# A change to a kernel

A Trainium2 kernel in raw Bass. Each change is traced through the code before it is run; then its result is given, and at the end why.

## The inputs

From the reference program:

~~~python
kernel_name = 'mk_gnn_resnorm_d1_gnn_r8_b1df4f'
_drawn_inputs = setup_inputs
def setup_inputs(seed: int=0):
    np.random.seed(seed)
    _w = jnp.asarray
    def _rec_inputs():
        import jax
        import jax.numpy as jnp
        _gk = jax.random.key(seed)
        x = -0.0005121 + 1.001 * jax.random.normal(jax.random.fold_in(_gk, 1), (6250, 64), jnp.float32)
        src = jax.random.randint(jax.random.fold_in(_gk, 2), (200000,), 0, 6250, jnp.int32)
        dst = jnp.minimum((6250 * jax.random.uniform(jax.random.fold_in(_gk, 3), (200000,)) ** 2.0).astype(jnp.int32), 49999)
        _o = jnp.argsort(dst, stable=True)
        src = src[_o]
        dst = dst[_o]
        edge_attr_64 = -6.74381e-05 + 0.999835 * jax.random.normal(jax.random.fold_in(_gk, 11), (200000, 64), jnp.float32)
        return (x, src, dst, edge_attr_64)
    x, src, dst, edge_attr_64 = _rec_inputs()
    def _L0_gnn_setup():
        import jax, jax.numpy as jnp
        import numpy as np
        N_NODES = 6250
        N_EDGES = 156250
        D_NODE = 64
        D_EDGE = 64
        M_OUT = 64
        U_OUT = 64
        key = jax.random.key(seed)
        k1, k2, k3, k4, k5, k6 = jax.random.split(key, 6)
        H = jax.random.normal(k1, (N_NODES, D_NODE), dtype=jnp.float32)
        Xe = jax.random.normal(k2, (N_EDGES, D_EDGE), dtype=jnp.float32)
        id_Xe = jax.random.randint(k3, (2, N_EDGES), 0, N_NODES, dtype=jnp.int64)
        M_W = jax.random.normal(k4, (M_OUT, D_NODE + D_EDGE), dtype=jnp.float32) * 0.05
        M_b = jnp.zeros((M_OUT,), dtype=jnp.float32)
        U_W = jax.random.normal(k5, (U_OUT, D_NODE + M_OUT), dtype=jnp.float32) * 0.05
        U_b = jnp.zeros((U_OUT,), dtype=jnp.float32)
        return {'H': H, 'Xe': Xe, 'id_Xe': id_Xe, 'M_W': M_W, 'M_b': M_b, 'U_W': U_W, 'U_b': U_b}
    _L0_gnn_all = _L0_gnn_setup()
    _L0_gnn_in = {k: v for k, v in _L0_gnn_all.items() if k in ('M_W', 'M_b', 'U_W', 'U_b')}
    del _L0_gnn_all
    return {'x': x, 'src': src, 'dst': dst, 'edge_attr_64': edge_attr_64, 'L0_gnn_M_W': _L0_gnn_in['M_W'], 'L0_gnn_M_b': _L0_gnn_in['M_b'], 'L0_gnn_U_W': _L0_gnn_in['U_W'], 'L0_gnn_U_b': _L0_gnn_in['U_b']}
def setup_inputs(seed=0):
    import zlib
    import numpy as np
    out = dict(_drawn_inputs(seed))
    spreads = {'L0_gnn_M_b': (0.0, 0.1), 'L0_gnn_U_b': (0.0, 0.1)}
    factors = {}
    for name, (base, spread) in spreads.items():
        noise = np.random.default_rng([zlib.crc32(name.encode()), seed]).standard_normal(out[name].shape)
        drawn = base * np.exp(spread * noise) if base else spread * noise
        out[name] = jnp.asarray(drawn.astype(out[name].dtype))
    for name, factor in factors.items():
        out[name] = (out[name] * factor).astype(out[name].dtype)
    return out
~~~

## The kernel

This version passes the check below. Parts that the changes do not touch are left out, as marked.

~~~python
import numpy as np
import concourse.bass as bass
from concourse import mybir
from contextlib import ExitStack
def gnn_residual_layernorm_kernel(
    nc: bass.Bass,
    x: bass.AP,
    src: bass.AP,
    dst: bass.AP,
    edge_attr: bass.AP,
    M_W: bass.AP,
    M_b: bass.AP,
    U_W: bass.AP,
    U_b: bass.AP,
    out: bass.AP,
):
    fp32 = mybir.dt.float32
    bf16 = mybir.dt.bfloat16
    i32 = mybir.dt.int32
    i16 = mybir.dt.int16
    ALU = mybir.AluOpType
    ACT = mybir.ActivationFunctionType
    AX = mybir.AxisListType
    P = 128
    N, D = x.shape
    NE = src.shape[0]
    TILES = 8
    PAIRS = TILES // 2
    CHUNK = TILES * P
    NC = NE // CHUNK
    TAIL = NE - NC * CHUNK
    TW = TAIL // P
    TP = TAIL - TW * P
    TT = TW + 1
    TQ = -(-TT // 2)
    W = 128
    NW = -(-N // W)
    NFULL = N // W
    NLAST = N - NFULL * W
    WIN = 72
    NWIN = -(-N // WIN)
    assert N <= 32767 and P == 128
    X = 5
    RT = 6
    RUN = RT * P
    G = 6
    SLOTS = 3
    FB = 8
    XB = 4
    X_FIRST = NFULL // 2 // FB * FB
    LAG = 2
    EPS = 1e-5
    NB = NC - P
    NB0 = NB // 16 * 16
    assert 0 < TP and TT <= TILES and 0 < NB < P
    def picked_tiles(c):
        if not X <= c < NC:
            return []
        return [TILES - 2, TILES - 1] if c % 3 == 0 or c % 72 == 4 else [TILES - 1]
    ROWS_TILE = TILES - 2
    ROWS_EVERY = 9
    ROWS_AT_ONCE = 16
    row_chunks = [c for c in range(2 * ROWS_EVERY + 1, NC, ROWS_EVERY) if ROWS_TILE not in picked_tiles(c)]
    row_steps = {row_chunks[t] - s: (t, P - s * ROWS_AT_ONCE - ROWS_AT_ONCE)
                 for t in range(len(row_chunks)) for s in range(-(-P // ROWS_AT_ONCE))}
    assert ROWS_EVERY * ROWS_AT_ONCE >= P and len(row_chunks) == len(range(2 * ROWS_EVERY + 1, NC, ROWS_EVERY))
    def gathered_tiles(c):
        if c == NC:
            return list(range(TT))
        return [j for j in range(TILES)
                if j not in picked_tiles(c) and not (c in row_chunks and j == ROWS_TILE)]
    picks = [(c, j) for c in range(NC + 1) for j in picked_tiles(c)]
    picks_of = {c: [k for k, (d, j) in enumerate(picks) if d == c] for c in range(NC + 3)}
    def gathered_by(c):
        return 16 * sum(len(gathered_tiles(d)) for d in range(c % G, c + 1, G))
    def loaded_by(c):
        return sum(16 if d < X else 32 for d in range(c % SLOTS, c + 1, SLOTS))
    edge_whole = edge_attr[0:X * CHUNK, :].rearrange("(c p j) d -> c p (j d)", p=P, j=TILES)
    edge_rows = edge_attr[0:NC * CHUNK, :].rearrange("(c e) d -> c e d", e=CHUNK)
    edge_runs = edge_rows[:, 0:RUN, :].rearrange("c (p j) d -> c p (j d)", p=P)
    edge_ones = edge_rows[:, RUN:CHUNK, :].rearrange("c (t e) d -> c e t d", e=P)
    def first_chunks(edge_values):
        return edge_values[0:X * CHUNK].rearrange("(c p j) -> p c j", p=P, j=TILES)
    def chunk_rows(edge_values):
        return edge_values[0:NC * CHUNK].rearrange("(c n) -> c n", n=CHUNK)
    T0, T1 = NC * CHUNK, NC * CHUNK + TW * P
    def tail_parts(edge_values):
        return (edge_values[T0:T1].rearrange("(p j) -> p j", p=P),
                edge_values[T1:NE].rearrange("(p j) -> p j", p=TP))
    edge_tail = (edge_attr[T0:T1, :].rearrange("(p j) d -> p (j d)", p=P), edge_attr[T1:NE, :])
    src_chunks = src[0:NC * CHUNK].rearrange("(c a n) -> c a n", a=1, n=CHUNK)
    dst_tail_row = dst[T0:NE].rearrange("(c n) -> c n", c=1)
# ... lines 93 to 95 left out
    with ctx:
        def sb(name, shape, dt=fp32):
            return ctx.enter_context(nc.sbuf_tensor(name, shape, dt))
        def pb(name):
            return ctx.enter_context(nc.psum_tensor(name, [P, 512], fp32))
        Y_rows = nc.dram_tensor("Y_rows", [N, D], fp32, kind="Internal").ap()
        Y_blocks = Y_rows[0:NFULL * W, :].rearrange("(b p) d -> p b d", p=W)
        def sem(name):
            return ctx.enter_context(nc.semaphore(name))
        src_first = sb("src_first", [P, X, TILES], i32)
        dst_first = sb("dst_first", [P, X, TILES], i32)
        src_all = sb("src_all", [P, NC, TILES], i32)
        dst_all = sb("dst_all", [P, NC, TILES])
        src_last = sb("src_last", [P, TT], i32)
        dst_last = sb("dst_last", [P, TT], i32)
        gathered = [sb(f"gathered{u}", [P, TILES * D]) for u in range(G)]
        row_sources = sb("row_sources", [len(row_chunks), P], i32)
        row_tile = [sb(f"row_tile{u}", [P, D]) for u in range(2)]
        edges = [sb(f"edges{u}", [P, TILES * D]) for u in range(SLOTS)]
        edges_T = [sb(f"edges_T{u}", [P, PAIRS * P]) for u in range(SLOTS)]
        x_rows_T = sb("x_rows_T", [P, PAIRS * P])
        messages = [sb(f"messages{u}", [P, TILES * D]) for u in range(SLOTS)]
        onehot = [sb(f"onehot{u}", [P, TILES, WIN]) for u in range(SLOTS)]
        onehot_src = [sb(f"onehot_src{u}", [P, NW, P], bf16) for u in range(SLOTS)]
        src_spread = [sb(f"src_spread{u}", [P, 2 * P], i32) for u in range(SLOTS)]
        match = [sb(f"match{u}", [P, 2 * P], i16) for u in range(2)]
        XZ = sb("XZ", [P, NW * W + W])
        x_pairs_T = sb("x_pairs_T", [P, -(-NW // 2) * W])
        xb = sb("xb", [P, NW, D])
        Y = sb("Y", [P, NW, D])
# ... lines 126 to 131 left out
        ident = sb("ident", [P, P])
        count = sb("count", [P, WIN], i32)
        window_start = sb("window_start", [P, NWIN])
        window_start_i = sb("window_start_i", [P, NWIN], i32)
        block_start_i = sb("block_start_i", [P, NW], i32)
        ones = sb("ones", [1, P])
# ... lines 138 to 144 left out
        src_rows = [onehot_src[1][:, 8 * h:8 * h + 16, :].rearrange("p b e -> p (b e)").bitcast(i32)
                    for h in (0, 2)]
        dst_rows = [XZ[:, h * CHUNK:(h + 1) * CHUNK].bitcast(i32) for h in range(2)]
        src_float = [onehot_src[0][:, 16 * h:16 * h + 16, :].rearrange("p b e -> p (b e)").bitcast(fp32)
                     for h in range(2)]
        dst_float = [onehot_src[2][:, 16 * h:16 * h + 16, :].rearrange("p b e -> p (b e)").bitcast(fp32)
                     for h in range(2)]
        dst_tail = sb("dst_tail", [1, TAIL], i32)
        halves = [(0, P), (P, NB)]
        least = sb("least", [P, 3])
        most = sb("most", [P, 3])
        span = sb("span", [P, 3])
        base_row = sb("base_row", [1, 2 * P])
        base_i = sb("base_i", [1, 2 * P], i32)
        base = sb("base", [P, 2 * P])
        widest = sb("widest", [1, 1])
        spread = sb("spread", [1, 1], i32)
        update_T = [onehot[k][0:D, :, :].rearrange("p t w -> p (t w)")[:, 0:XB * W] for k in range(SLOTS)]
        total = sb("total", [P, NW])
        mean = sb("mean", [P, NW])
        var = sb("var", [P, NW])
        std = sb("std", [P, NW])
        eps_col = sb("eps_col", [P, 1])
        p_edges_T = pb("p_edges_T")
        p_messages = [pb(f"p_messages{u}") for u in range(SLOTS)]
        p_dve = pb("p_dve")
        p_bc = pb("p_bc")
        p_pick = [pb(f"p_pick{u}") for u in range(2)]
        p_Y = [p_edges_T, p_bc]
        p_weights = p_bc
        p_spread = p_pick[0]
        p_index = p_pick
        p_x_rows_T = p_pick[1]
        p_update_T = p_messages
        p_update = p_Y
        p_count = p_dve[:, 0:WIN]
        p_match = [p_dve[:, P + u * P:P + (u + 1) * P].bitcast(i32) for u in range(2)]
        p_windows = [p_messages[u][D:P, 0:WIN] for u in range(SLOTS)]
        s_ident = sem("s_ident")
        s_iota = sem("s_iota")
        s_cleared = sem("s_cleared")
        s_eps = sem("s_eps")
        s_w_loaded = sem("s_w_loaded")
        s_bias_loaded = sem("s_bias_loaded")
        s_x_loaded = sem("s_x_loaded")
        s_x_more_loaded = sem("s_x_more_loaded")
        s_x_rest_loaded = sem("s_x_rest_loaded")
        s_src_first_loaded = sem("s_src_first_loaded")
        s_dst_first_loaded = sem("s_dst_first_loaded")
        s_src_rows_loaded = [sem(f"s_src_rows_loaded{h}") for h in range(2)]
        s_dst_rows_loaded = [sem(f"s_dst_rows_loaded{h}") for h in range(2)]
        s_dst_tail_loaded = sem("s_dst_tail_loaded")
        s_src_float = sem("s_src_float")
        s_dst_float = sem("s_dst_float")
        s_index_T = sem("s_index_T")
        s_index_even = sem("s_index_even")
        s_index_odd = sem("s_index_odd")
        s_last_cleared = sem("s_last_cleared")
        s_src_last_loaded = sem("s_src_last_loaded")
        s_dst_last_loaded = sem("s_dst_last_loaded")
        s_w_T = sem("s_w_T")
        s_w_ready = sem("s_w_ready")
        s_x_T = sem("s_x_T")
        s_x_copied = sem("s_x_copied")
        s_XZ = sem("s_XZ")
        s_least = sem("s_least")
        s_least_T = sem("s_least_T")
        s_base_row = sem("s_base_row")
        s_base_spread = sem("s_base_spread")
        s_base = sem("s_base")
        s_base_copied = sem("s_base_copied")
        s_dve = sem("s_dve")
        s_edges_loaded = [sem(f"s_edges_loaded{u}") for u in range(SLOTS)]
        s_gathered = [sem(f"s_gathered{u}") for u in range(G)]
        s_row_sources_loaded = sem("s_row_sources_loaded")
        s_rows_landed = [sem(f"s_rows_landed{u}") for u in range(2)]
        s_rows_copied = sem("s_rows_copied")
        s_edges_T = sem("s_edges_T")
        s_edges_T_copied = sem("s_edges_T_copied")
        s_x_rows_T = sem("s_x_rows_T")
        s_x_rows_T_copied = sem("s_x_rows_T_copied")
        s_rows_added = sem("s_rows_added")
        s_summed = sem("s_summed")
        s_messages = sem("s_messages")
        s_onehot = sem("s_onehot")
        s_chunk_added = sem("s_chunk_added")
        s_window = sem("s_window")
        s_window_added = sem("s_window_added")
        s_src_spread = [sem(f"s_src_spread{u}") for u in range(SLOTS)]
        s_match = sem("s_match")
        s_match_copied = sem("s_match_copied")
        s_onehot_src = sem("s_onehot_src")
        s_picked = sem("s_picked")
        s_pick_summed = sem("s_pick_summed")
        s_block_start = sem("s_block_start")
        s_Y_high = sem("s_Y_high")
        s_Y_rest = sem("s_Y_rest")
        s_Y_middle = sem("s_Y_middle")
        s_Y_low = sem("s_Y_low")
        s_Y_summed = sem("s_Y_summed")
        s_Y = sem("s_Y")
        s_Y_stored = sem("s_Y_stored")
        s_update_T = sem("s_update_T")
        s_update_relu = sem("s_update_relu")
        s_update = sem("s_update")
        s_h = sem("s_h")
        s_mean = sem("s_mean")
        s_centered = sem("s_centered")
        s_squared = sem("s_squared")
        s_var = sem("s_var")
        s_std = sem("s_std")
        s_scale = sem("s_scale")
        s_normed = sem("s_normed")
        s_out = sem("s_out")
        groups = [(b, min(b + FB, NW)) for b in range(0, NW, FB)]
        stores = sum((min(b1, NFULL) > b0) + (b1 > NFULL) for b0, b1 in groups)
        x_groups = [(b, min(b + XB, NW)) for b in range(0, NW, XB)]
        y_halves = [slice(0, X_FIRST), slice(X_FIRST, NW)]
        index_batches = [(h, t) for h in range(2) for t in (0, TILES // 2)]
        block = ctx.enter_context(nc.Block())
        @block.sync
        def _(sp):
# ... lines 267 to 278 left out
            def load_edges(c):
# ... lines 280 to 284 left out
                elif c < NC:
                    sp.dma_start(edges[u][:, 0:RT * D], edge_runs[c]).then_inc(s_edges_loaded[u], 16)
                    sp.dma_start(edges[u][:, RT * D:TILES * D].rearrange("p (t d) -> p t d", d=D),
                                 edge_ones[c]).then_inc(s_edges_loaded[u], 16)
                else:
                    sp.dma_start(edges[u][:, 0:TW * D], edge_tail[0]).then_inc(s_edges_loaded[u], 16)
                    sp.dma_start(edges[u][0:TP, TW * D:TT * D], edge_tail[1]).then_inc(s_edges_loaded[u], 16)
            for c in range(SLOTS):
                load_edges(c)
            sp.wait_ge(s_last_cleared, 1)
            for tail, last, loaded in ((tail_parts(src), src_last, s_src_last_loaded),
                                       (tail_parts(dst), dst_last, s_dst_last_loaded)):
                sp.dma_start(last[:, 0:TW], tail[0]).then_inc(loaded, 16)
                sp.dma_start(last[0:TP, TW:TT], tail[1]).then_inc(loaded, 16)
            for g, (b0, b1) in enumerate(groups):
                sp.wait_ge(s_Y, g + 1)
# ... lines 301 to 308 left out
            def load_rows(t, r0):
                r1, r0 = r0 + ROWS_AT_ONCE, max(r0, 0)
                if t >= 2 and r0 == 0:
                    sp.wait_ge(s_rows_copied, t - 1)
                _, ends = nc.values_load_multi_w_load_instructions(
                    row_sources[t:t + 1, r0:r1], engines=(mybir.EngineType.SP,), min_val=0, max_val=N - 1,
                    skip_runtime_bounds_check_because="the ends of edges are nodes")
                for r, end in zip(range(r0, r1), ends):
                    sp.dma_start(row_tile[t % 2][r:r + 1, :], Y_rows[bass.ds(end, 1), :]).then_inc(s_rows_landed[t % 2], 16)
            for c in range(SLOTS, NC + 1):
                load_edges(c)
# ... lines 320 to 333 left out
        def _(pool):
            nc.gpsimd.memset(ident[:, :], 0.0).then_inc(s_ident, 1)
            pool.wait_ge(s_ident, 1)
            nc.gpsimd.affine_select(out=ident[:, :], in_=ident[:, :], compare_op=ALU.not_equal, fill=1.0,
                                    base=0, pattern=[[-1, P]], channel_multiplier=1).then_inc(s_ident, 1)
            nc.gpsimd.iota(count[:, :], pattern=[[1, WIN]], base=0, channel_multiplier=0)
            nc.gpsimd.iota(window_start_i[:, :], pattern=[[WIN, NWIN]], base=0, channel_multiplier=0)
            nc.gpsimd.iota(block_start_i[:, :], pattern=[[W, NW]], base=0, channel_multiplier=0)
            nc.gpsimd.iota(node_i[:, :], pattern=[[1, 1]], base=0, channel_multiplier=1).then_inc(s_iota, 1)
            def gather(c, j, index, table, parts=P):
                nc.gpsimd.indirect_dma_start(
                    out=gathered[c % G][0:parts, j * D:(j + 1) * D], out_offset=None, in_=table,
                    in_offset=bass.IndirectOffsetOnAxis(ap=index, axis=0),
                ).then_inc(s_gathered[c % G], 16)
            pool.wait_ge(s_src_first_loaded, 16)
# ... lines 349 to 361 left out
            for j in gathered_tiles(NC):
                parts = TP if j == TT - 1 else P
                gather(NC, j, src_last[0:parts, j:j + 1], Y_rows, parts)
            pool.drain()
            def apply_to_rows(g, values, op, done):
                b0, b1 = groups[g]
                nc.gpsimd.tensor_tensor(h[:, b0:b1, :], h[:, b0:b1, :],
                                        values[:, b0:b1].unsqueeze(2).to_broadcast([P, b1 - b0, D]),
                                        op).then_inc(done, 1)
            for g in range(len(groups) + LAG + 1):
                if g < len(groups):
                    pool.wait_ge(s_mean, g + 1)
                    apply_to_rows(g, mean, ALU.add, s_centered)
                if g > LAG:
                    pool.wait_ge(s_scale, g - LAG)
                    apply_to_rows(g - LAG - 1, std, ALU.mult, s_normed)
        @block.scalar
        def _(act):
            def load_rows(rows, values, loaded):
                for h0, (b0, n) in enumerate(halves):
                    full = n // 16 * 16
                    act.dma_start(rows[h0][0:full, :], chunk_rows(values)[b0:b0 + full, :]).then_inc(loaded[h0], 16)
                    if full < n:
                        act.dma_start(rows[h0][full:n, :],
                                      chunk_rows(values)[b0 + full:b0 + n, :]).then_inc(loaded[h0], 16)
            load_rows(src_rows, src, s_src_rows_loaded)
            load_rows(dst_rows, dst, s_dst_rows_loaded)
            act.dma_start(dst_tail[:, :], dst_tail_row).then_inc(s_dst_tail_loaded, 16)
            act.dma_start(dst_first[:, :, :], first_chunks(dst)).then_inc(s_dst_first_loaded, 16)
            def spread_src(c):
                q, j = c - X, picked_tiles(c)[0]
                if q >= SLOTS:
                    act.wait_ge(s_match, q - SLOTS + 1)
                act.dma_start(src_spread[q % SLOTS][:, 0:(TILES - j) * P],
                              src_chunks[c][:, j * P:CHUNK].to_broadcast([P, (TILES - j) * P])
                              ).then_inc(s_src_spread[q % SLOTS], 16)
            for c in range(X, X + SLOTS):
                spread_src(c)
            act.wait_ge(s_eps, 1)
            nc.scalar.activation(std[:, 0:1], eps_col[:, 0:1], ACT.Sqrt)
            def rows_to_float(h0, rows, floats, loaded, done):
                n = halves[h0][1]
                act.wait_ge(loaded[h0], 16 * (1 + (n % 16 > 0)))
                nc.scalar.copy(floats[h0][0:n, :], rows[h0][0:n, :]).then_inc(done, 1)
            def copy_even_index(batch, target):
                h0, t = index_batches[batch % len(index_batches)]
                b0, n = halves[h0]
                act.wait_ge(s_index_T, batch + 1)
                nc.scalar.copy(target[:, b0:b0 + n, t:t + PAIRS].rearrange("p c j -> p j c"),
                               p_index[0][:, 0:PAIRS * n].rearrange("p (j c) -> p j c", j=PAIRS)
                               ).then_inc(s_index_even, 1)
# ... lines 413 to 420 left out
            def copy_block_start(b0, b1):
                nc.scalar.copy(block_start[:, b0:b1, :], block_start_i[:, b0:b1].unsqueeze(2)
                               .to_broadcast([P, b1 - b0, P])).then_inc(s_block_start, 1)
            def copy_high(g):
                b0, b1 = groups[g]
                act.wait_ge(s_Y, g + 1)
                nc.scalar.copy(Y_parts[:, b0:b1, 0:D], Y[:, b0:b1, :]).then_inc(s_Y_high, 1)
            def copy_middle(half):
                act.wait_ge(s_Y_rest, (X_FIRST // FB, len(groups))[half])
                nc.scalar.copy(Y_parts[:, y_halves[half], D:2 * D], sq[:, y_halves[half], :]).then_inc(s_Y_middle, 1)
            for g, (b0, b1) in enumerate(groups):
                act.wait_ge(s_x_T, g + 1)
                pairs, rows = -(-(b1 - b0) // 2), min(b1 - b0, 2) * D
                nc.scalar.copy(x_pairs_T[0:rows, b0 // 2 * W:(b0 // 2 + pairs) * W],
                               p_messages[g % SLOTS][0:rows, 0:pairs * W]).then_inc(s_x_copied, 1)
                if g >= 2:
                    copy_high(g - 2)
            for g in range(len(groups) - 2, len(groups)):
                copy_high(g)
            def copy_edges_T(c):
                pairs = PAIRS if c < NC else TQ
                act.wait_ge(s_edges_T, c + 1)
                nc.scalar.copy(edges_T[c % SLOTS][:, 0:pairs * P], p_edges_T[:, 0:pairs * P]
                               ).then_inc(s_edges_T_copied, 1)
            def copy_x_rows_T(c):
                act.wait_ge(s_x_rows_T, c + 1)
                nc.scalar.copy(x_rows_T[:, :], p_x_rows_T[:, 0:PAIRS * P]).then_inc(s_x_rows_T_copied, 1)
            def match_src(c):
                q, n = c - X, len(picks_of[c]) * P
                act.wait_ge(s_src_spread[q % SLOTS], 16 * (q // SLOTS + 1))
                if q >= 2:
                    act.wait_ge(s_match_copied, q - 1)
                nc.scalar.activation(match[q % 2][:, 0:n], src_spread[q % SLOTS][:, 0:n], ACT.Identity,
                                     bias=minus_node[:, 0:1]).then_inc(s_match, 1)
            def rectify(c):
                pairs = PAIRS if c < NC else TQ
                act.wait_ge(s_rows_added, c + 1)
                nc.scalar.activation(messages[c % SLOTS][:, 0:pairs * P], p_messages[c % SLOTS][:, 0:pairs * P],
                                     ACT.Relu).then_inc(s_messages, 1)
            def copy_rows(c):
                t = row_chunks.index(c)
                act.wait_ge(s_rows_landed[t % 2], 16 * P * (t // 2 + 1))
                nc.scalar.copy(gathered[c % G][:, ROWS_TILE * D:(ROWS_TILE + 1) * D], row_tile[t % 2][:, :]
                               ).then_inc(s_rows_copied, 1)
            x_rows_of = XZ[0:D, 0:NFULL * W].rearrange("d (q two w) -> d q two w", two=2, w=W)
            pairs_T = x_pairs_T[:, 0:NFULL // 2 * W].rearrange("p (q w) -> p q w", w=W)
            copy_edges_T(0)
            copy_x_rows_T(0)
            for c in range(NC + 1):
# ... lines 470 to 486 left out
                elif c == X + 3:
                    nc.scalar.copy(XZ[0:D, NFULL * W:NW * W],
                                   x_pairs_T[0:D, NFULL // 2 * W:(NFULL // 2 + 1) * W]).then_inc(s_XZ, 1)
            act.wait_ge(s_bias_loaded, 2 * 16)
            def relu_update(k):
                b0, b1 = x_groups[k]
                if k >= SLOTS:
                    act.wait_ge(s_update, k - SLOTS + 1)
                act.wait_ge(s_update_T, k + 1)
                nc.scalar.activation(update_T[k % SLOTS][:, 0:(b1 - b0) * W],
                                     p_update_T[k % SLOTS][0:D, 0:(b1 - b0) * W],
                                     ACT.Relu, bias=u_bias[:, 0:1]).then_inc(s_update_relu, 1)
            def square(g):
                b0, b1 = groups[g]
                act.wait_ge(s_centered, g + 1)
                nc.scalar.activation(sq[:, b0:b1, :], h[:, b0:b1, :], ACT.Square).then_inc(s_squared, 1)
            def root(g):
                b0, b1 = groups[g]
                act.wait_ge(s_var, g + 1)
                nc.scalar.activation(std[:, b0:b1], var[:, b0:b1], ACT.Sqrt, bias=eps_col[:, 0:1],
                                     scale=1.0 / D).then_inc(s_std, 1)
# ... lines 508 to 515 left out
        def _(dve):
            chain = [0]
            def link(ins):
                chain[0] += 1
                ins.then_inc(s_dve, 1)
                dve.wait_ge(s_dve, chain[0])
# ... lines 522 to 537 left out
            def copy_odd_index(batch, target):
                h0, t = index_batches[batch % len(index_batches)]
                b0, n = halves[h0]
                dve.wait_ge(s_index_T, batch + 1)
                nc.vector.tensor_copy(target[:, b0:b0 + n, t:t + PAIRS].rearrange("p c j -> p j c"),
                                      p_index[1][:, 0:PAIRS * n].rearrange("p (j c) -> p j c", j=PAIRS)
                                      ).then_inc(s_index_odd, 1)
            def check_dst(k, n, rows):
                nc.vector.tensor_reduce(least[0:n, k:k + 1], rows, AX.X, ALU.min)
                link(nc.vector.tensor_reduce(most[0:n, k:k + 1], rows, AX.X, ALU.max))
                return nc.vector.tensor_tensor(span[0:n, k:k + 1], most[0:n, k:k + 1], least[0:n, k:k + 1],
                                               ALU.subtract)
            copy_odd_index(1, src_all)
            copy_odd_index(3, src_all)
            for h0, (b0, n) in enumerate(halves):
                dve.wait_ge(s_dst_rows_loaded[h0], 16 * (1 + (n % 16 > 0)))
                check_dst(h0, n, dst_rows[h0][0:n, :])
            dve.wait_ge(s_dst_tail_loaded, 16)
            check_dst(2, 1, dst_tail[:, :]).then_inc(s_least, 1)
# ... lines 557 to 564 left out
            link(nc.vector.tensor_tensor(widest[:, :], widest[:, :], span[0:1, 2:3], ALU.max))
            nc.vector.tensor_scalar(spread[:, :], widest[:, :], float(WIN), None, ALU.is_ge).then_inc(s_base, 1)
            dve.wait_ge(s_base_spread, 1)
            nc.vector.tensor_copy(base[:, 0:NC + 1], p_bc[:, 0:NC + 1]).then_inc(s_base_copied, 1)
# ... lines 569 to 572 left out
            def first_rest(g):
                b0, b1 = groups[g]
                dve.wait_ge(s_Y_high, g + 1)
                nc.vector.tensor_tensor(sq[:, b0:b1, :], Y[:, b0:b1, :], Y_parts[:, b0:b1, 0:D],
                                        ALU.subtract).then_inc(s_Y_rest, 1)
            def second_rest(half):
                dve.wait_ge(s_Y_middle, half + 1)
                nc.vector.tensor_tensor(Y_parts[:, y_halves[half], 2 * D:3 * D], sq[:, y_halves[half], :],
                                        Y_parts[:, y_halves[half], D:2 * D], ALU.subtract).then_inc(s_Y_low, 1)
            dve.wait_ge(s_bias_loaded, 2 * 16)
            for g, (b0, b1) in enumerate(groups):
                dve.wait_ge(s_Y_summed, g + 1)
                nc.vector.tensor_tensor(Y[:, b0:b1, :],
                                        p_Y[g % 2][:, 0:(b1 - b0) * D].rearrange("p (b d) -> p b d", d=D),
                                        m_bias[:, :, :].to_broadcast([P, b1 - b0, D]), ALU.add).then_inc(s_Y, 1)
                if g >= 2:
                    first_rest(g - 2)
            for g in range(len(groups) - 2, len(groups)):
                first_rest(g)
            nc.vector.memset(XZ[D:P, :], 0.0)
            dve.wait_ge(s_base_copied, 1)
            dve.wait_ge(s_base, 1)
            count_b = p_count.unsqueeze(1).to_broadcast([P, TILES, WIN])
            def ends_of(c):
                return (dst_all[:, c, :], TILES) if c < NC else (dst_last[:, :], TT)
            def compare(c, start):
                nodes, tiles = ends_of(c)
                nc.vector.scalar_tensor_tensor(
                    out=onehot[c % SLOTS][:, 0:tiles, :], in0=count_b[:, 0:tiles, :], scalar=start,
                    in1=nodes.unsqueeze(2).to_broadcast([P, tiles, WIN]),
                    op0=ALU.add, op1=ALU.is_equal).then_inc(s_onehot, 1)
            def sum_pick(k):
                c, j = picks[k]
                dve.wait_ge(s_picked, k + 1)
                nc.vector.tensor_reduce(
                    gathered[c % G][:, j * D:(j + 1) * D],
                    p_pick[k % 2][:, 0:3 * D].rearrange("p (t d) -> p d t", d=D), AX.X, ALU.add
                ).then_inc(s_pick_summed, 1)
            def add_rows(c):
                dve.wait_ge(s_summed, c + 1)
                if c < X:
                    sums = p_messages[c % SLOTS][:, :].rearrange("p (t d) -> p t d", d=D)
                    nc.vector.tensor_tensor(sums, sums, m_bias[:, :, :].to_broadcast([P, TILES, D]),
                                            ALU.add).then_inc(s_rows_added, 1)
                else:
                    cols = (TILES if c < NC else TT) * D
                    dve.wait_ge(s_gathered[c % G], gathered_by(c))
                    if c in row_chunks:
                        dve.wait_ge(s_rows_copied, row_chunks.index(c) + 1)
                    if picks_of[c]:
                        dve.wait_ge(s_pick_summed, picks_of[c][-1] + 1)
                    sums = p_messages[c % SLOTS][:, 0:cols]
                    nc.vector.tensor_tensor(sums, sums, gathered[c % G][:, 0:cols], ALU.add).then_inc(s_rows_added, 1)
            def copy_match(c):
                q, n = c - X, len(picks_of[c]) * D
                dve.wait_ge(s_match, q + 1)
                nc.vector.tensor_scalar(p_match[q % 2][:, 0:n], match[q % 2][:, 0:2 * n].bitcast(i32), 0, None,
                                        ALU.bitwise_or).then_inc(s_match_copied, 1)
                dve.wait_ge(s_match_copied, q + 1)
            def compare_src(c, k):
                q, t = c - X, k - picks_of[c][0]
                if k >= SLOTS:
                    dve.wait_ge(s_picked, k - SLOTS + 1)
                sources = p_match[q % 2][:, t * D:(t + 1) * D].bitcast(i16)
                nc.vector.tensor_tensor(onehot_src[k % SLOTS][:, :, :],
                                        sources.unsqueeze(1).to_broadcast([P, NW, P]),
                                        block_start[:, :, :], ALU.is_equal).then_inc(s_onehot_src, 1)
            def add_window(c):
                start = dve.value_load(base_i[0:1, c:c + 1], min_val=0, max_val=N - 1)
                dve.wait_ge(s_window, c + 1)
                columns = XZ[D:P, bass.ds(start, WIN)]
                nc.vector.tensor_tensor(columns, columns, p_windows[c % SLOTS], ALU.add).then_inc(s_chunk_added, 1)
            def add_all_windows(c):
                with dve.Fori(0, NWIN) as w:
                    compare(c, window_start[:, bass.ds(w, 1)])
                    dve.wait_ge(s_window, c * NWIN + w + 1)
                    columns = XZ[D:P, bass.ds(w * WIN, WIN)]
                    nc.vector.tensor_tensor(columns, columns, p_windows[c % SLOTS],
                                            ALU.add).then_inc(s_window_added, 1)
                dve.wait_ge(s_window_added, (c + 1) * NWIN)
                dve.sem_inc(s_chunk_added, 1)
            def chunks(narrow):
                dve.wait_ge(s_dst_last_loaded, 2 * 16)
                for c in range(NC + 1):
                    for k in picks_of[c]:
                        sum_pick(k)
                    if narrow:
                        compare(c, base[:, c:c + 1])
                        if c > 0:
                            add_window(c - 1)
                    elif c > 0:
                        add_all_windows(c - 1)
                    add_rows(c)
                    if c < 2:
                        second_rest(c)
                    if c == X - 2:
                        dve.wait_ge(s_block_start, 2)
                    if picks_of[c + 2]:
                        copy_match(c + 2)
                    for k in picks_of[c + 2]:
                        compare_src(c + 2, k)
                if narrow:
                    add_window(NC)
                else:
                    add_all_windows(NC)
            is_spread = dve.value_load(spread[0:1, 0:1], min_val=0, max_val=1)
            with dve.If(is_spread == 0):
                chunks(True)
            with dve.Else():
                chunks(False)
            def add_x(g):
                b0, b1 = groups[g]
                hg = h[:, b0:b1, :]
                dve.wait_ge(s_update, min((g + 1) * FB // XB, len(x_groups)))
                nc.vector.tensor_tensor(hg, p_update[g % 2][:, 0:(b1 - b0) * D].rearrange("p (b d) -> p b d", d=D),
                                        xb[:, b0:b1, :], ALU.add).then_inc(s_h, 1)
                dve.wait_ge(s_h, g + 1)
                link(nc.vector.reduce_sum(total[:, b0:b1], hg, AX.X))
                nc.vector.tensor_scalar(mean[:, b0:b1], total[:, b0:b1], -1.0 / D, None,
                                        ALU.mult).then_inc(s_mean, 1)
            def sum_squares(g):
                b0, b1 = groups[g]
                dve.wait_ge(s_squared, g + 1)
                nc.vector.reduce_sum(var[:, b0:b1], sq[:, b0:b1, :], AX.X).then_inc(s_var, 1)
            def invert(g):
                b0, b1 = groups[g]
                dve.wait_ge(s_std, g + 1)
                nc.vector.reciprocal(std[:, b0:b1], std[:, b0:b1]).then_inc(s_scale, 1)
            for g in range(len(groups) + LAG + 1):
                if g < len(groups):
                    add_x(g)
                if LAG <= g < len(groups) + LAG:
                    sum_squares(g - LAG)
                if g > LAG:
                    invert(g - LAG - 1)
        @block.tensor
        def _(pe):
            def turn_index(batch, floats, ready):
                h0, t = index_batches[batch % len(index_batches)]
                n = halves[h0][1]
                pe.wait_ge(ready, h0 + 1)
                if batch >= 2:
                    pe.wait_ge((s_index_even, s_index_odd)[batch % 2], batch // 2)
                for j in range(t, t + PAIRS):
                    ends = floats[h0][0:n, j:RUN:RT] if j < RT else floats[h0][0:n, j * P:(j + 1) * P]
                    last = nc.tensor.transpose(p_index[batch % 2][:, (j - t) * n:(j - t + 1) * n], ends,
                                               ident[0:n, 0:n])
                last.then_inc(s_index_T, 1)
            def spread_base():
                pe.wait_ge(s_least, 1)
                for k, n in ((0, P), (1, NB)):
                    nc.tensor.transpose(p_spread[0:1, k * P:k * P + n], least[0:n, k:k + 1], ident[0:n, 0:n])
                    last = nc.tensor.transpose(p_spread[0:1, (2 + k) * P:(2 + k) * P + n], span[0:n, k:k + 1],
                                               ident[0:n, 0:n])
                last.then_inc(s_least_T, 1)
                pe.wait_ge(s_base_row, 1)
                nc.tensor.matmul(p_bc[:, 0:NC + 1], ones[0:1, :], base_row[0:1, 0:NC + 1],
                                 start=True, stop=True).then_inc(s_base_spread, 1)
            def transpose_x(g):
# ... lines 732 to 738 left out
                for b in range(b0, b1, 2):
                    n = min(2, b1 - b)
                    last = nc.tensor.transpose(p_messages[g % SLOTS][0:n * D, (b - b0) // 2 * W:((b - b0) // 2 + 1) * W],
                                               xb[:, b:b + n, :].rearrange("p n d -> p (n d)"), ident[:, :])
                last.then_inc(s_x_T, 1)
            def sum_Y(g):
                b0, b1 = groups[g]
                pe.wait_ge(s_x_copied, g + 1)
                if g >= 2:
                    pe.wait_ge(s_Y, g - 1)
                for b in range(b0, b1, 2):
                    width = min(2, b1 - b) * D
                    last = nc.tensor.matmul(p_Y[g % 2][:, (b - b0) * D:(b - b0) * D + width],
                                            x_pairs_T[0:width, b // 2 * W:(b // 2 + 1) * W],
                                            w_gathered[0:width, 0:width], start=True, stop=True)
                last.then_inc(s_Y_summed, 1)
            pe.wait_ge(s_ident, 2)
            pe.wait_ge(s_w_loaded, 2 * 16)
            for k, w in enumerate((m_stage[:, 0, :, :].rearrange("o t d -> o (t d)"),
                                   m_stage[:, 1, :, :].rearrange("o t d -> o (t d)"), u_stage[:, :])):
                last = nc.tensor.transpose(p_weights[:, k * D:(k + 1) * D], w, ident[0:D, 0:D])
            last.then_inc(s_w_T, 1)
            for batch in range(4):
                turn_index(batch, src_float, s_src_float)
# ... lines 763 to 775 left out
            def transpose_edges(c):
                u = c % SLOTS
                pe.wait_ge(s_edges_loaded[u], loaded_by(c))
                for q in range(PAIRS if c < NC else TQ):
                    last = nc.tensor.transpose(p_edges_T[:, q * P:(q + 1) * P], edges[u][:, q * P:(q + 1) * P],
                                               ident[:, :])
                last.then_inc(s_edges_T, 1)
            def transpose_x_rows(c):
                pe.wait_ge(s_gathered[c % G], gathered_by(c))
                for q in range(PAIRS):
                    last = nc.tensor.transpose(p_x_rows_T[:, q * P:(q + 1) * P], gathered[c % G][:, q * P:(q + 1) * P],
                                               ident[:, :])
                last.then_inc(s_x_rows_T, 1)
            def add_edges(c):
                u, pairs = c % SLOTS, PAIRS if c < NC else TQ
                if c >= SLOTS:
                    pe.wait_ge(s_chunk_added, c - SLOTS + 1)
                pe.wait_ge(s_edges_T_copied, c + 1)
                for q in range(pairs):
                    last = nc.tensor.matmul(p_messages[u][:, q * P:(q + 1) * P], edges_T[u][:, q * P:(q + 1) * P],
                                            w_edges[:, :], start=(q == 0), stop=(c >= X and q == pairs - 1))
                if c < X:
                    pe.wait_ge(s_x_rows_T_copied, c + 1)
                    for q in range(PAIRS):
                        last = nc.tensor.matmul(p_messages[u][:, q * P:(q + 1) * P], x_rows_T[:, q * P:(q + 1) * P],
                                                w_gathered[:, :], start=False, stop=(q == PAIRS - 1))
                last.then_inc(s_summed, 1)
            def pick(k):
                if k == 0:
                    pe.wait_ge(s_Y_low, 2)
                if k >= 2:
                    pe.wait_ge(s_pick_summed, k - 1)
                pe.wait_ge(s_onehot_src, k + 1)
                for b in range(NW):
                    last = nc.tensor.matmul(p_pick[k % 2][:, 0:3 * D], onehot_src[k % SLOTS][:, b, :],
                                            Y_parts[:, b, :], start=(b == 0), stop=(b == NW - 1))
                last.then_inc(s_picked, 1)
            def sum_window(c):
                u, tiles = c % SLOTS, TILES if c < NC else TT
                for j in range(tiles):
                    last = nc.tensor.matmul(p_windows[u], messages[u][:, j * D:(j + 1) * D],
                                            onehot[u][:, j, :], start=(j == 0), stop=(j == tiles - 1))
                last.then_inc(s_window, 1)
            def one_window(c):
                pe.wait_ge(s_messages, c + 1)
                pe.wait_ge(s_onehot, c + 1)
                sum_window(c)
            def all_windows(c):
                pe.wait_ge(s_messages, c + 1)
                with pe.Fori(0, NWIN) as w:
                    pe.wait_ge(s_onehot, c * NWIN + w + 1)
                    sum_window(c)
            def chunks(windows):
                transpose_edges(0)
                transpose_x_rows(0)
                for c in range(NC + 1):
                    add_edges(c)
                    if c > 0:
                        windows(c - 1)
                    if c < NC:
                        transpose_edges(c + 1)
                    if c + 1 < X:
                        transpose_x_rows(c + 1)
                    for k in picks_of[c + 1]:
                        pick(k)
                windows(NC)
            pe.wait_ge(s_base, 1)
            is_spread = pe.value_load(spread[0:1, 0:1], min_val=0, max_val=1)
            with pe.If(is_spread == 0):
                chunks(one_window)
            with pe.Else():
                chunks(all_windows)
            pe.wait_ge(s_chunk_added, NC + 1)
            pe.wait_ge(s_XZ, 1)
            def sum_update(k):
                b0, b1 = x_groups[k]
                if k >= SLOTS:
                    pe.wait_ge(s_update_relu, k - SLOTS + 1)
                nc.tensor.matmul(p_update_T[k % SLOTS][0:D, 0:(b1 - b0) * W], w_update[:, :],
                                 XZ[:, b0 * W:b1 * W], start=True, stop=True).then_inc(s_update_T, 1)
            def turn_update(k):
                g = k * XB // FB
                first = groups[g][0]
                if g >= 2:
                    pe.wait_ge(s_h, g - 1)
                pe.wait_ge(s_update_relu, k + 1)
                b0, b1 = x_groups[k]
                for b in range(b0, b1):
                    last = nc.tensor.transpose(p_update[g % 2][:, (b - first) * D:(b - first + 1) * D],
                                               update_T[k % SLOTS][:, (b - b0) * W:(b - b0 + 1) * W],
                                               ident[0:D, 0:D])
                last.then_inc(s_update, 1)
            for k in range(len(x_groups) + 1):
                if k < len(x_groups):
# ... lines 870 to 872 left out
_INS = ['x', 'src', 'dst', 'edge_attr_64', 'L0_gnn_M_W', 'L0_gnn_M_b', 'L0_gnn_U_W', 'L0_gnn_U_b']
_OUTS = [((6250, 64), 'float32')]
def kernel(**inputs):
# ... lines 876 to 881 left out
    for name in _INS:
        a = _np.ascontiguousarray(inputs[name])
        arrays[f"in_{name}_dram"] = a
        args.append(nc.dram_tensor(f"in_{name}_dram", a.shape, _mybir.dt.from_np(a.dtype), kind="ExternalInput").ap())
    for i, (shape, dtype) in enumerate(_OUTS):
        dt = _mybir.dt.from_np(_np.dtype(dtype))
        args.append(nc.dram_tensor(f"out_{i}_dram", shape, dt, kind="ExternalOutput").ap())
    gnn_residual_layernorm_kernel(nc, *args)
    r = _run(nc, [arrays], core_ids=[0])
    return r.results[0]["out_0_dram"]
~~~

## The check

Each version is built for the chip and then run in the instruction-level simulator with its race detector on. The run must end, and the outputs must be finite and agree with the reference within bounds. A version can fail by a data race, a semaphore race, a deadlock, NaN or inf, wrong values, a read of memory that it has not written, or a refusal by the build. The simulator fills memory that was never written with NaN and refuses most reads of bytes that still belong to an earlier tile.

## Change 1, to the kernel above

~~~diff
--- before.py
+++ after.py
@@ -56,7 +56,7 @@
     def picked_tiles(c):
         if not X <= c < NC:
             return []
-        return [TILES - 2, TILES - 1] if c % 3 == 0 or c % 72 == 4 else [TILES - 1]
+        return [TILES - 2, TILES - 1] if c % 9 in (0, 3, 6) or c % 18 == 8 else [TILES - 1]
     ROWS_TILE = TILES - 2
     ROWS_EVERY = 9
     ROWS_AT_ONCE = 16
@@ -179,7 +179,7 @@
         p_update = p_Y
         p_count = p_dve[:, 0:WIN]
         p_match = [p_dve[:, P + u * P:P + (u + 1) * P].bitcast(i32) for u in range(2)]
-        p_windows = [p_messages[u][D:P, 0:WIN] for u in range(SLOTS)]
+        p_windows = [[p_messages[u][h0 * D:(h0 + 1) * D, 0:WIN] for h0 in range(2)] for u in range(SLOTS)]
         s_ident = sem("s_ident")
         s_iota = sem("s_iota")
         s_cleared = sem("s_cleared")
@@ -230,6 +230,7 @@
         s_chunk_added = sem("s_chunk_added")
         s_window = sem("s_window")
         s_window_added = sem("s_window_added")
+        s_even_added = sem("s_even_added")
         s_src_spread = [sem(f"s_src_spread{u}") for u in range(SLOTS)]
         s_match = sem("s_match")
         s_match_copied = sem("s_match_copied")
@@ -637,18 +638,31 @@
                 nc.vector.tensor_tensor(onehot_src[k % SLOTS][:, :, :],
                                         sources.unsqueeze(1).to_broadcast([P, NW, P]),
                                         block_start[:, :, :], ALU.is_equal).then_inc(s_onehot_src, 1)
-            def add_window(c):
+            def add_even(c, columns):
+                nc.vector.tensor_tensor(columns, columns, p_windows[c % SLOTS][0], ALU.add).then_inc(s_even_added, 1)
+            def add_odd(c, columns):
+                return nc.vector.tensor_tensor(columns, columns, p_windows[c % SLOTS][1], ALU.add)
+            def window_columns(c):
                 start = dve.value_load(base_i[0:1, c:c + 1], min_val=0, max_val=N - 1)
+                return XZ[D:P, bass.ds(start, WIN)]
+            def start_window(c):
+                columns = window_columns(c)
+                if c > 0:
+                    dve.wait_ge(s_chunk_added, c)
                 dve.wait_ge(s_window, c + 1)
-                columns = XZ[D:P, bass.ds(start, WIN)]
-                nc.vector.tensor_tensor(columns, columns, p_windows[c % SLOTS], ALU.add).then_inc(s_chunk_added, 1)
+                add_even(c, columns)
+                return columns
+            def end_window(c, columns):
+                dve.wait_ge(s_even_added, c + 1)
+                add_odd(c, columns).then_inc(s_chunk_added, 1)
             def add_all_windows(c):
                 with dve.Fori(0, NWIN) as w:
                     compare(c, window_start[:, bass.ds(w, 1)])
                     dve.wait_ge(s_window, c * NWIN + w + 1)
                     columns = XZ[D:P, bass.ds(w * WIN, WIN)]
-                    nc.vector.tensor_tensor(columns, columns, p_windows[c % SLOTS],
-                                            ALU.add).then_inc(s_window_added, 1)
+                    add_even(c, columns)
+                    dve.wait_ge(s_even_added, c * NWIN + w + 1)
+                    add_odd(c, columns).then_inc(s_window_added, 1)
                 dve.wait_ge(s_window_added, (c + 1) * NWIN)
                 dve.sem_inc(s_chunk_added, 1)
             def chunks(narrow):
@@ -659,10 +673,12 @@
                     if narrow:
                         compare(c, base[:, c:c + 1])
                         if c > 0:
-                            add_window(c - 1)
+                            columns = start_window(c - 1)
                     elif c > 0:
                         add_all_windows(c - 1)
                     add_rows(c)
+                    if narrow and c > 0:
+                        end_window(c - 1, columns)
                     if c < 2:
                         second_rest(c)
                     if c == X - 2:
@@ -672,7 +688,7 @@
                     for k in picks_of[c + 2]:
                         compare_src(c + 2, k)
                 if narrow:
-                    add_window(NC)
+                    end_window(NC, start_window(NC))
                 else:
                     add_all_windows(NC)
             is_spread = dve.value_load(spread[0:1, 0:1], min_val=0, max_val=1)
@@ -813,8 +829,8 @@
             def sum_window(c):
                 u, tiles = c % SLOTS, TILES if c < NC else TT
                 for j in range(tiles):
-                    last = nc.tensor.matmul(p_windows[u], messages[u][:, j * D:(j + 1) * D],
-                                            onehot[u][:, j, :], start=(j == 0), stop=(j == tiles - 1))
+                    last = nc.tensor.matmul(p_windows[u][j % 2], messages[u][:, j * D:(j + 1) * D],
+                                            onehot[u][:, j, :], start=(j < 2), stop=(j >= tiles - 2))
                 last.then_inc(s_window, 1)
             def one_window(c):
                 pe.wait_ge(s_messages, c + 1)
~~~

### Trace

1. Hunks in order.
 - `picked_tiles`: the two-tile condition becomes `c % 9 in (0, 3, 6) or c % 18 == 8`. It feeds `picks`, `gathered_tiles`, `gathered_by`, `row_chunks`, `match` widths and `onehot_src` slots.
 - `p_windows[u]`: now two views of bank `p_messages[u]`, partitions 0-63 and 64-127, columns 0-71.
 - New semaphore `s_even_added`.
 - `add_window` splits into `start_window` (even half) and `end_window` (odd half). `add_all_windows` does both halves per trip.
 - `chunks` on the DVE: `end_window(c - 1, columns)` follows `add_rows(c)`, and the tail calls both back to back.
 - `sum_window`: target `p_windows[u][j % 2]`, `start=(j < 2)`, `stop=(j >= tiles - 2)`.

2. Constants. NC = 195, TAIL = 320, TW = 2, TP = 64, TT = 3, NW = 49, NWIN = 87, SLOTS = 3, G = 6, X = 5.

3. Does the new pick rule break the row-chunk assertion? `c % 9 in (0,3,6)` equals `c % 3 == 0`. The extra chunks are 8, 26, 44, ..., 188, in place of 76 and 148. `row_chunks` starts at 19 with step 9, so c % 9 is 1: neither a multiple of 3 nor 8 mod 9. All 20 entries (19 to 190) survive, and `row_steps` is unchanged.

4. Do two adjacent double chunks deadlock over `onehot_src`? The picks are c=5: k0; c=6: k1, k2; c=7: k3; c=8: k4, k5; c=9: k6, k7. DVE trip 7 runs `compare_src(9, 7)`, which waits `s_picked` >= 5, that is pick 4. PE runs pick 4 in its trip 7, after `add_edges(7)`, `windows(6)` and `transpose_edges(8)`. Pick 4 needs `s_pick_summed` >= 3 (k2, summed in DVE trip 6) and `s_onehot_src` >= 5 (DVE trip 6). `add_edges(7)` needs `s_chunk_added` >= 5, given by `end_window(4)` in DVE trip 5. `windows(6)` needs `rectify(6)`, which follows `add_rows(6)` in trip 6. Nothing required lies behind the waiting compare. The middle chunks 26/27 have the same pattern, and so do 188/189; chunk 194 is single.

5. Are the pick buffers reused safely? Pick k writes `p_pick[k % 2]` only after `s_pick_summed` >= k-1, so k-2 has been read out. `sum_pick` for c=8, j=6 writes slot 2 of `gathered`, last read by `transpose_x_rows(2)`. The DVE waited `s_summed` >= 3 in `add_rows(2)`, behind that transpose. `gathered_by(8)` counts 8 tiles for c=2 and 6 for c=8, from the same function the gathers loop over. The widths for two picks (256 int16, 128 int32) fit `match` and `p_match`. The Pool's and part of ScalarE's per-chunk loops are left out; nothing is claimed about them.

6. Do the two matmul groups in one bank destroy each other? j=0 starts on partitions 0-63 (quadrants 0, 1) and j=1 starts on 64-127 (quadrants 2, 3). The Trainium skill's PSUM page says that a first matmul clears bits over the bank only on the quadrants written, and that groups in different quadrants are independent. Thus j=1 leaves the even group intact. j=2,4,6 accumulate there, and j=3,5,7 accumulate above. Stops are at 6 and 7. For the tail, j=0,1 start; j=1 stops the odd group and j=2 the even one. Both halves are fully written in either case. M=64 at column tile 0 or 64 is a legal position, and the width 72 stays inside one bank.

7. Do the even matmuls overwrite messages still needed? Partitions 0-63 of columns 0-71 previously kept message sums during the window step. `one_window` waits `s_messages` >= c+1, the increment of `rectify(c)`, which has by then read all those columns into SBUF. The next `add_edges(c+3)` opens with `start=True` at q=0 over 128 partitions, clearing the bits on both halves; q=1..3 then overwrite.

8. Does the later odd add collide with PE? For u = c % 3, PE's next write to the bank is `add_edges(c+3)`, which waits `s_chunk_added` >= c+1. That increment comes from `add_odd`, issued after `dve.wait_ge(s_even_added, c + 1)`. Both reads are finished. Between the halves `add_rows(c+1)` uses bank (c+1) % 3, another bank. `last.then_inc(s_window, 1)` sits on the last matmul; the tensor engine page of the Trainium skill says matmuls complete in program order, so the other half is complete too, the tail's j=1 before j=2 included.

9. Are XZ read-modify-writes ordered? Window starts of consecutive chunks can overlap. `start_window(c)` waits `s_chunk_added` >= c, hence the previous odd add. c=0 has no wait; the preceding writer is `memset(XZ[D:P])`, with several DVE instructions between, including the whole of trip 0 and its semaphore waits, and a later `add_rows(0)` and `compare(1)`. The odd add waits for its even add. Values: c=0 wants 1, c=97 wants 98, c=195 wants 196; each increment occurs once and only after the preceding wait.

10. Are the DVE operands legal? in0 and output are XZ partitions 64-127 in SBUF; in1 is PSUM at partition 0, all 64 high. Only one input is PSUM, and only one is SBUF, so the two-SBUF-input quadrant refusal does not apply. All data is fp32.

11. Could the moved instruction order cause a cycle? DVE trip c: `start_window(c-1)` needs `windows(c-1)`, after `add_edges(c)`, which needs `s_chunk_added` >= c-2 from `end_window(c-3)` in trip c-2. `add_rows(c)` needs the same `add_edges(c)`. No wait reaches `end_window(c-1)`. The tail: `windows(195)` needs `add_rows(195)` in trip 195, then both halves run.

12. Onehot reuse: `compare(c)` rewrites slot c % 3; `s_window` >= c-2 was waited in trip c-2. `messages` reuse: `rectify(c)` waits `s_rows_added`, issued behind the `s_window` >= c wait. Both hold.

13. Wide branch: even, wait `c * NWIN + w + 1`, odd, then the next `compare`, whose `s_onehot` releases PE to overwrite. The compare follows the odd add on DVE's strict FIFO, and the even add is awaited. The maximum count 196·87 = 17052 equals that of `s_window`. It still signals `s_chunk_added` once per chunk.

14. The column register is loaded in `start_window` and used again after `add_rows`; no other DVE `value_load` lies between them. One added semaphore brings the printed total to roughly 90. The final PE wait `s_chunk_added` >= 196 covers both halves before `p_update_T` reuses partitions 0-63.

15. No fault was found. The riskiest new access is the even group sharing the bank with the odd one; the quadrant split in `start=(j < 2)` closes it, and `dve.wait_ge(s_even_added, c + 1)` closes the double add. The forecast is a pass, with residual risk in the unseen loops.

Verdict before the run: it passes the check (chance of passing: 88 in 100).

### Result

The version passed the check. It also gave the right result on a Trainium2 chip.

## Why change 1 passed

A near version failed with a data race:

~~~text
RaceCondition: Single-core race (core 0)
READ(XZ) without proper synchronization with prior op WRITE(XZ) which is DVE instruction #58, but this READ is only synchronized with DVE instructions through #57.
Prior Instruction I-24887 : DVE TensorTensor wait:S[s_even_added]>=1 out=[dt.float32@XZ_set:R[DVE_tmp_24882][[6400, 64], [1, 72]]] in=[dt.float32@XZ_set:R[DVE_tmp_24882][[6400, 64], [1, 72]], dt.float32@p_messages0_set+32768:[[512, 64], [1, 72]]] op=AluOpType.add  update:S[s_chunk_added]++1
[cut]
~~~

From that version to this one:

~~~diff
--- before.py
+++ after.py
@@ -648,4 +648,6 @@
             def start_window(c):
                 columns = window_columns(c)
+                if c > 0:
+                    dve.wait_ge(s_chunk_added, c)
                 dve.wait_ge(s_window, c + 1)
                 add_even(c, columns)
~~~

The easiest place to break was the read-modify-write of `XZ` from one chunk to the next, whose windows can overlap. The change puts `end_window(c - 1, columns)` after `add_rows(c)`. `start_window(c)` waits `s_window` >= c+1. That count comes through `s_messages` and `s_rows_added` from `add_rows(c)`, and through `s_onehot` from `compare(c)`. Both are issued before `end_window(c - 1, columns)`, so `s_window` does not cover the odd add.

In the kernel before the change, `add_window(c - 1)` stood before `add_rows(c)`, so the same chain covered it without a wait of its own. Now `dve.wait_ge(s_chunk_added, c)` does this, since the odd add increments `s_chunk_added`.

The near version lacks only that wait. Its message names as prior write DVE #58, with `wait:S[s_even_added]>=1` and `update:S[s_chunk_added]++1`: the odd add of chunk 0. Synchronization reached only #57, likely `add_rows(1)`; the reader is likely the even add of `start_window(1)`. Within a chunk, `dve.wait_ge(s_even_added, c + 1)` orders the two adds.

The rule comes from the message, and the Vector engine page agrees that queue order does not make a same-engine read-after-write safe. The near version on a chip: not run.

The trace in hindsight. Step 9 decided it with "`start_window(c)` waits `s_chunk_added` >= c", but it did not show that `s_window` had stopped covering the odd add. For c=0 it cites "a later `add_rows(0)`"; that call lies inside trip 0. The memset is covered because `s_window` >= 1 needs `s_onehot` >= 1, from `compare(0)` issued after it. Step 10 says "PSUM at partition 0, all 64 high"; the odd view starts at partition 64. Step 5 left the unprinted Pool and ScalarE loops open; the pass settles them for these inputs in the run, and the chip result was right too. No result shows that step 13's wide branch ran.

To carry over. When a read-modify-write is split and its last half moves past the instruction whose semaphore chain used to cover it, check that the next overlapping access still stands behind a wait on a count that covers that last half, such as its own completion count, or behind an explicit drain, even on the same Vector queue.
